# A change to a kernel

A Trainium2 kernel in raw Bass. Each change is traced through the code before it is run; then its result is given, and at the end why.

## The kernel

This version passes the check below. Parts that the changes do not touch are left out, as marked.

~~~python
import math
from contextlib import ExitStack
import concourse.bass as bass
from concourse import mybir
F32 = mybir.dt.float32
F32R = mybir.dt.float32r
BF16 = mybir.dt.bfloat16
ALU = mybir.AluOpType
ACT = mybir.ActivationFunctionType
AX = mybir.AxisListType
NB = 4
TOK = 256
CH = 2048
NI = 128
# ... lines 15 to 25 left out
        self.engine, self.made = engine, {}
    def wait_ge(self, sem, value):
        if value > self.made.get(sem.name, 0):
            self.engine.wait_ge(sem, value)
            self.made[sem.name] = value
def f32(ap):
    return ap.bitcast(F32)
COLS = {}
def _cols():
    at = 0
    for a in range(2):
        for name, n in (("ln_s", 2), ("ln_o", 2), ("bq", 16), ("bk", 16), ("bv", 16),
                        ("bias_k", 16), ("bias_v", 16)):
            COLS[name, a] = (at, n)
            at += n
    for m in range(3):
        for name, n in (("m_s", 2), ("m_o", 2), ("m_b1", 8)):
            COLS[name, m] = (at, n)
            at += n
    for name, n in (("l_s", 2), ("l_o", 2)):
        COLS[name, 1] = (at, n)
        at += n
    for l in (1, 2, 3):
        for name, n in (("qb", 2), ("kb", 2)):
            COLS[name, l] = (at, n)
            at += n
    return at
NCOL = _cols()
ROWS = {n: i for i, n in enumerate(("bo0", "bo1", "b2_0", "vb1", "ob1", "b2_1", "vb2", "ob2", "b2_2",
                                    "vb3", "ob3", "gamma", "beta"))}
NROW = len(ROWS)
# ... lines 57 to 68 stand in the diff
    return PIECE_AT["c", half, 1] + 1
def pieces_at(t, place):
    if t <= 14:
        k = 7 + 2 * t + place
        return [k] if k < 36 else []
    if 55 <= t <= 70:
        return [36 + 2 * (t - 55) + place]
    if 119 <= t <= 130:
        return [68 + 2 * (t - 119) + place]
    return []
def split_done(S, w, n):
    on_pool = sum(k in ON_POOL for k in range(n))
    w.wait_ge(S["dve_split"], n - on_pool)
    if on_pool:
        w.wait_ge(S["pool_split"], on_pool)
def mm3(pe, o, wh, wl, xh, xl, first, last, skip=False):
    pe.matmul(o, wh, xh, start=first, stop=False, skip_group_check=skip)
    pe.matmul(o, wh, xl, start=False, stop=False, skip_group_check=skip)
    return pe.matmul(o, wl, xh, start=False, stop=last, skip_group_check=skip)
def ln_stats(dve, w, S, tag, k, src, scr, rms=False):
    st, mv, rs = scr["st"], scr["mv"], scr["rs"]
    dve.bn_stats(st[:, 0, :], src[:, 0, :])
    dve.bn_stats(st[:, 1, :], src[:, 1, :]).then_inc(S[tag + "_stats"])
    w.wait_ge(S[tag + "_stats"], k + 1)
    dve.bn_aggr(mv[:, 0, :], st[:, 0, :])
    dve.bn_aggr(mv[:, 1, :], st[:, 1, :]).then_inc(S[tag + "_moments"])
    if rms:
        w.wait_ge(S[tag + "_moments"], k + 1)
        dve.tensor_tensor(rs[:, 0:2], mv[:, :, 0], mv[:, :, 0], ALU.mult).then_inc(S[tag + "_square"])
        w.wait_ge(S[tag + "_square"], k - 19)
        dve.tensor_tensor(mv[:, :, 1], mv[:, :, 1], rs[:, 0:2], ALU.add).then_inc(S[tag + "_power"])
def ln_rsqrt(pool, w, S, tag, k, scr, eps, neghalf, rms=False):
# ... lines 101 to 106 left out
    pool.tensor_scalar(rs[:, 2:4], mv[:, :, 1], eps, None, ALU.add).then_inc(S[tag + "_eps"])
    w.wait_ge(S[tag + "_eps"], k + 1)
    pool.tensor_tensor(rs[:, 4:6], rs[:, 2:4], neghalf, ALU.pow).then_inc(S[tag + "_rsqrt"])
def ln_norm(dve, w, S, tag, k, src, scr, rms=False):
    mv, rs, xn = scr["mv"], scr["rs"], scr["xn"]
    w.wait_ge(S[tag + "_rsqrt"], k + 1)
    for t in range(2):
        if rms:
            m = dve.tensor_scalar(xn[:, t, :], src[:, t, :], rs[:, 4 + t:5 + t], None, ALU.mult)
        else:
            m = dve.tensor_scalar(xn[:, t, :], src[:, t, :], mv[:, t, 0:1], rs[:, 4 + t:5 + t],
                                  ALU.subtract, ALU.mult)
# ... lines 119 to 122 left out
def turn4(pe, bank, src, ident):
    for d in range(2):
        for t in range(2):
            m = pe.transpose(bank[:, d * 256 + t * 128:d * 256 + t * 128 + 128],
# ... lines 127 to 153 left out
class Tiles:
    def __init__(self, memory):
        self.memory, self.places, self.at = memory, [], {}
    def __call__(self, name, shape, dt=F32, above=0):
        tile, place = self.memory.take(name, shape, dt, above)
        self.places.append(place)
        self.at.setdefault(name, place[0])
# ... lines 161 to 164 left out
class Common:
    def __init__(self, nc, top, dram):
        self.nc, self.dram = nc, dram
        self.S = Sems(nc, top)
# ... lines 169 to 172 left out
        self.W, self.slot = {}, {}
    def tiles(self):
        return Tiles(self.memory)
    def take_slots(self, names, above=0):
        for n in names:
            self.slot[n] = self.tiles()
            self.W[n] = self.slot[n](f"W{n}x", [128, 2 * CH], F32R, above)
# ... lines 180 to 187 left out
    def col(self, name, i, j=0, n=1):
        at = COLS[name, i][0] + j
        return self.cols[:, at:at + n]
def piece_sp(c, k):
    S, r, p = c.S, k % 4, PIECES[k]
    if k > 3:
        split_done(S, c.sp_w, k - 3)
    if p[0] == "c":
        src = c.dram["ctx"][128 * p[2]:128 * p[2] + 128, 512 * p[1]:512 * p[1] + 512]
    else:
        src = c.dram["wts"][p[1]][:, 512 * p[3]:512 * p[3] + 512]
    c.sp.dma_start(c.stage[:, r, :], src).then_inc(S[f"ld_piece{r}"], 16)
def piece_parts(c, k):
    p = PIECES[k]
    src = c.stage[:, k % 4, :]
    if p[0] == "c":
        cc = slice(512 * p[1], 512 * p[1] + 512)
        return src, c.CTh[:, p[2], cc], c.CTl[:, p[2], cc], 1.0
    _, chunk, slot, j = p
    scale = (SC if chunk < 16 else QSCALE.get(chunk, 1.0)) if j == 0 else 1.0
    w = c.W[slot]
    return src, w[:, 512 * j:512 * j + 512], w[:, CH + 512 * j:CH + 512 * j + 512], scale
def piece_act(c, k):
    S, w = c.S, c.act_w
    src, hi, lo, scale = piece_parts(c, k)
    w.wait_ge(S[f"ld_piece{k % 4}"], 16 * (k // 4 + 1))
    p = PIECES[k]
    if p[0] == "w" and 8 <= p[1] < 16:
        w.wait_ge(S["pe_w"], 48 + 2 * p[2] + 2)
    if p[0] == "w" and 16 <= p[1] < 22:
        w.wait_ge(S["pe_w"], 112 + 2 * p[2] + 2)
    if p[0] == "w" and p[1] == 23:
        w.wait_ge(S["t_st"], 64 + 3 * 32)
    if p[0] == "w" and p[1] == 24:
        w.wait_ge(S["h_c"], 8)
    if scale != 1.0:
        c.act.activation(hi, src, ACT.Identity, scale=scale).then_inc(S["act_split"])
    else:
        c.act.copy(hi, src).then_inc(S["act_split"])
def piece_dve(c, k):
    S, w = c.S, c.dve_w
    src, hi, lo, scale = piece_parts(c, k)
    w.wait_ge(S["act_split"], k + 1)
    if scale != 1.0:
        c.dve.scalar_tensor_tensor(out=lo, in0=src, scalar=scale, in1=f32(hi), op0=ALU.mult,
                                   op1=ALU.subtract).then_inc(S["dve_split"])
    else:
        c.dve.tensor_tensor(lo, src, f32(hi), ALU.subtract).then_inc(S["dve_split"])
def piece_pool(c, k):
    S, w = c.S, c.pool_w
    src, hi, lo, scale = piece_parts(c, k)
    w.wait_ge(S["act_split"], k + 1)
    c.pool.tensor_tensor(lo, src, f32(hi), ALU.subtract).then_inc(S["pool_split"])
class Mlp:
# ... lines 242 to 248 left out
    def take(self, c, above):
# ... lines 250 to 253 left out
        self.hTh, self.hTl = sb("mhTh", [128, 2, 512], F32R), sb("mhTl", [128, 2, 512], F32R)
# ... lines 255 to 258 left out
    def tokens(self, c, b):
        h, l = (c.hTh, c.hTl) if b < 2 else (self.hTh, self.hTl)
        x = slice((b % 2) * 256, (b % 2) * 256 + 256)
        return h[:, :, x], l[:, :, x]
    def moving(self, c, g, d):
        h, l = (c.hTh, c.hTl) if g == 0 else (self.hTh, self.hTl)
# ... lines 265 to 268 left out
    S, w = c.S, c.pe_w
# ... lines 270 to 279 left out
def mlp_ahead_dve(c, s, b, x):
    S, dve, w, m, scr = c.S, c.dve, c.dve_w, s.m, s.scr(c, b)
# ... lines 282 to 287 left out
    elif x == "scale":
        w.wait_ge(S["m_hT"], 4 * m + b + 1)
        for d in range(2):
            ps = s.M[b][:, d * 256:d * 256 + 256]
            if s.rms:
                z = dve.tensor_scalar(scr["xn"][:, d, :], ps, c.col("m_s", m, d), None, ALU.mult)
            else:
                z = dve.tensor_scalar(scr["xn"][:, d, :], ps, c.col("m_s", m, d), c.col("m_o", m, d), ALU.mult,
                                      ALU.add)
        z.then_inc(S["m_hf"])
    elif x == "parts":
        h, l = s.tokens(c, b)
        w.wait_ge(S["m_hhi"], 4 * m + b + 1)
        dve.tensor_tensor(l, scr["xn"][:], f32(h), ALU.subtract).then_inc(S["m_hlo"])
def mlp_sp(c, s, prev, nxt):
    sp, w, S = c.sp, c.sp_w, c.S
# ... lines 304 to 307 left out
    for i in sorted(s.pieces):
        for k in s.pieces[i]:
            piece_sp(c, k)
# ... lines 311 to 313 left out
def mlp_fc1(c, s, prev, i):
    S, pe, w, m = c.S, c.pe, c.pe_w, s.m
    g, f = i // 8, i % 8
    W = c.W[s.wa]
    split_done(S, w, chunk_done(16 + 3 * m, 2 + f // 4))
# ... lines 319 to 327 left out
    for d in range(2):
        o = d * 1024 + f * 128
        h, l = s.moving(c, g, d)
        z = mm3(pe, s.F[i % 2][:], W[:, o:o + 128], W[:, CH + o:CH + o + 128], h, l, d == 0, d == 1)
    z.then_inc(S["m_f1"])
def mlp_gelu(c, s, i):
    S, act, w, m = c.S, c.act, c.act_w, s.m
    I = 16 * m + i
    w.wait_ge(S["m_f1"], I + 1)
    w.wait_ge(S["m_gl"], I - 1)
    act.activation(s.G[:, i % 2, :], s.F[i % 2][:], s.gelu, bias=c.col("m_b1", m, i % 8)).then_inc(S["m_gelu"])
# ... lines 339 to 341 left out
def mlp_low(c, s, i):
    S, dve, w, I = c.S, c.dve, c.dve_w, 16 * s.m + i
    w.wait_ge(S["m_gh"], I + 1)
    w.wait_ge(S["m_f2"], I - 1)
    dve.tensor_tensor(s.GL[:, i % 2, :], s.G[:, i % 2, :], f32(s.GH[:, i % 2, :]), ALU.subtract).then_inc(S["m_gl"])
def mlp_pe(c, s, prev, nxt):
    S, pe, w, m = c.S, c.pe, c.pe_w, s.m
    cb = 17 + 3 * m
    def fc2(i):
        g, f = i // 8, i % 8
        W = c.W[s.wb]
        w.wait_ge(S["m_gl"], 16 * m + i + 1)
        split_done(S, w, chunk_done(cb, f // 2))
        if f == 0:
            if m == 0:
                w.wait_ge(S["dve_kl"], NI)
# ... lines 358 to 366 left out
        for t in range(4):
            z = mm3(pe, s.A2[g][t // 2][:, (t % 2) * 256:(t % 2) * 256 + 256],
                    s.GH[:, i % 2, t * 128:t * 128 + 128], s.GL[:, i % 2, t * 128:t * 128 + 128],
                    W[:, f * 256:f * 256 + 256], W[:, CH + f * 256:CH + f * 256 + 256],
# ... lines 371 to 389 left out
def mlp_act(c, s, prev, nxt):
    S, act, w, m = c.S, c.act, c.act_w, s.m
    before_end(c, w, prev)
    for i in range(17):
        if 2 <= i < 16:
            mlp_gelu(c, s, i)
        for k in s.pieces.get(i, ()):
            piece_act(c, k)
# ... lines 398 to 406 left out
def mlp_dve(c, s, prev, nxt):
    S, dve, w, m = c.S, c.dve, c.dve_w, s.m
    def residual(i):
        g = i // 8
        for b in (2 * g, 2 * g + 1):
# ... lines 412 to 414 left out
            dve.tensor_tensor(Xb, s.A2[g][b % 2][:].rearrange("p (a b) -> p a b", a=2), Xb, ALU.add
# ... lines 416 to 419 left out
    for i in range(17):
        if 1 <= i < 16:
            mlp_low(c, s, i)
        for k in s.pieces.get(i, ()):
            if k not in ON_POOL:
                piece_dve(c, k)
# ... lines 426 to 434 left out
def mlp_pool(c, s, prev, nxt):
    S, pool, w, m = c.S, c.pool, c.pool_w, s.m
    def out_bias(b):
        w.wait_ge(S["ln_xn"], s.ln + b + 1)
        w.wait_ge(S["ld_b2"], 16 * (m + 1))
        for t in range(2):
            z = pool.tensor_tensor(c.X[:, 2 * b + t, :], c.X[:, 2 * b + t, :], s.b2[:], ALU.add)
        z.then_inc(S["m_xb"])
    before_end(c, w, prev)
    for i in range(17):
# ... lines 445 to 447 left out
        for k in s.pieces.get(i, ()):
            if k in ON_POOL:
                piece_pool(c, k)
# ... lines 451 to 465 left out
def mlp_end(c, w, m):
    S = c.S
# ... lines 468 to 474 left out
    if m == 1:
        split_done(S, w, 96)
    if m == 2:
        split_done(S, w, 103)
# ... lines 479 to 482 left out
class Attn:
    def __init__(self, c, sb):
        self.QTh, self.QTl = sb("QTh", [128, 2, 256], F32R), sb("QTl", [128, 2, 256], F32R)
        self.KT = sb("KT", [128, 2, 2, 258], F32R)
        self.Vh, self.Vl = sb("Vh", [128, 2, 2, 256], F32R), sb("Vl", [128, 2, 2, 256], F32R)
        self.E = sb("E", [128, 3, 2, 258])
        self.PTh, self.PTl = sb("PTh", [128, 2, 256], F32R), sb("PTl", [128, 2, 256], F32R)
        self.OTh, self.OTl = sb("OTh", [128, 256], F32R), sb("OTl", [128, 256], F32R)
        self.nm, self.ls, self.rl = (sb(n, [128, 4, 2]) for n in ("nm", "ls", "rl"))
        self.U = sb("U", [128, 3, 2, 256])
        self.BK = sb("BK", [128, 16, 2, 2], F32R)
        self.bqs = sb("bqs", [128, 2, 16])
        self.bo = sb("bo", [128, 256])
        self.scr = c.scr
        self.accB, self.S0, self.S1, self.QKB, self.VB, self.PTB, self.OTB, self.MISC = c.B
def at_values(m):
    return m // 32, m % 8
def attn_sp(c, s):
    S, sp, w, dram = c.S, c.sp, c.sp_w, c.dram
    def load_x(b):
        sp.dma_start(c.X[:, 2 * b:2 * b + 2, :], dram["x"][b].rearrange("(t p) d -> p t d", p=128)
                     ).then_inc(S[f"ld_x{b}"], 16)
    def value_rows(m):
        a, p = at_values(m)
        w.wait_ge(S["dve_vb"], m - 2)
        sp.dma_start(s.U[:, m % 3], dram["vrows"][8 * a + p].rearrange("p (a b) -> p a b", a=2)
                     ).then_inc(S[f"ld_u{m % 3}"], 16)
    load_x(0)
    piece_sp(c, 0)
# ... lines 512 to 522 stand in the diff
        for place in range(2):
            for k in pieces_at(t, place):
                if k + 4 < 92:
                    piece_sp(c, k + 4)
        if t % 2 == 0 and t // 2 + 2 < NI // 2:
            value_rows(t // 2 + 2)
        if t in (1, 3, 5):
            load_x(t // 2 + 1)
        if t == 48:
            w.wait_ge(S["pool_xb"], 4)
            sp.dma_start(s.bo[:], dram["rows"][ROWS["bo1"]]).then_inc(S["ld_bo"], 16)
def attn_pe(c, s, nxt):
    S, pe, w = c.S, c.pe, c.pe_w
    def warm(n, bank):
        for _ in range(n):
            pe.matmul(bank[:, 0:256], c.units[:, 0:128], c.units[:], start=True, stop=True)
    def turn_x(n):
        w.wait_ge(S["ln_xn"], n + 1)
        w.wait_ge(S["ld_ident"], 16)
        w.wait_ge(S["dve_hf"], n)
        turn4(pe, s.MISC, s.scr["xn"], c.ident).then_inc(S["pe_hT"])
    def queries_keys(i):
        a, b, h = dec(i)
        ch, p, o = 8 * a + h // 2, h // 2, (h % 2) * 128
        n, W = 4 * a + b, c.W[h // 2]
        x = slice((n % 2) * 256, (n % 2) * 256 + 256)
        split_done(S, w, chunk_done(ch, 0))
        w.wait_ge(S["dve_hlo"], n + 1)
        w.wait_ge(S["dve_kl"], i)
        for d in range(2):
            at = d * 256 + o
            mm3(pe, s.QKB[:, 0:256], W[:, at:at + 128], W[:, CH + at:CH + at + 128],
                c.hTh[:, d, x], c.hTl[:, d, x], d == 0, d == 1)
        split_done(S, w, chunk_done(ch, 1))
        split_done(S, w, ctx_done(b // 2))
        for d in range(2):
# ... lines 559 to 564 stand in the diff
        p, t = h // 2, i % 2
        W = c.W[p]
        split_done(S, w, chunk_done(8 * a + p, 2))
        if t == 0:
            w.wait_ge(S["dve_v"], i // 2)
        for d in range(2):
            t0, at = b * 256 + t * 128, 1024 + d * 256
            m = mm3(pe, s.VB[:, t * 256:t * 256 + 256], c.CTh[:, d, t0:t0 + 128], c.CTl[:, d, t0:t0 + 128],
                    W[:, at:at + 256], W[:, CH + at:CH + at + 256], d == 0, d == 1)
        if t == 1:
            m.then_inc(S["pe_v"])
    def scores(i):
        j = i % 2
        w.wait_ge(S["dve_kl"], i + 1)
        w.wait_ge(S["pool_kcol"], i + 1)
        w.wait_ge(S["act_exp"], i)
        for t, bank in enumerate((s.S0, s.S1)):
            m = mm3(pe, bank[:, 0:258], s.QTh[:, j, t * 128:t * 128 + 128], s.QTl[:, j, t * 128:t * 128 + 128],
                    s.KT[:, j, 0, :], s.KT[:, j, 1, :], True, True)
        m.then_inc(S["pe_s"])
    def turn_p(i):
        w.wait_ge(S["pool_p"], i + 1)
        w.wait_ge(S["dve_pt"], i)
        for t in range(2):
            for k in range(2):
                m = pe.transpose(s.PTB[:, k * 256 + t * 128:k * 256 + t * 128 + 128],
                                 s.E[:, i % 3, t, k * 128:k * 128 + 128], c.ident[:])
        m.then_inc(S["pe_pT"])
    def attend(i):
        a, b, h = dec(i)
        j, o = (i // 2) % 2, (h % 2) * 128
        w.wait_ge(S["dve_pt"], i + 1)
        w.wait_ge(S["dve_v"], i // 2 + 1)
        w.wait_ge(S["dve_ot"], i)
        for k in range(2):
            m = mm3(pe, s.OTB[:, 0:256], s.Vh[:, j, k, o:o + 128], s.Vl[:, j, k, o:o + 128],
                    s.PTh[:, k, :], s.PTl[:, k, :], k == 0, k == 1)
        m.then_inc(S["pe_o"])
    def project(i):
        a, b, h = dec(i)
        n, p = i // 16, h // 2
        W, o = c.W[p], 1536 + (h % 2) * 256
        w.wait_ge(S["dve_ot"], i + 1)
# ... lines 608 to 613 stand in the diff
                    h == 0 and t == 0, h == 15, skip=True)
        m.then_inc(S["pe_w"])
# ... lines 616 to 628 stand in the diff
        if t in (NI + 1, NI + 2):
            mlp_fc1(c, nxt, None, t - NI - 1)
        if 3 <= t < NI + 3:
            attend(t - 3)
# ... lines 633 to 639 stand in the diff
            turn_x(t // 16 + 1)
        for b, x in AHEAD.get(t, ()):
            if x == "turn":
                if b == 0:
                    w.wait_ge(S["dve_hf"], 8)
                mlp_turn(c, nxt, b)
def attn_act(c, s, nxt):
    S, act, w = c.S, c.act, c.act_w
    def tokens_high(n):
        w.wait_ge(S["dve_hf"], n + 1)
        w.wait_ge(S["pe_qk"], 16 * (n - 1))
        act.copy(c.hTh[:, :, (n % 2) * 256:(n % 2) * 256 + 256], s.scr["xn"][:]).then_inc(S["act_hhi"])
    def queries_keys(i):
        a, b, h = dec(i)
        j = i % 2
        w.wait_ge(S["pe_qk"], i + 1)
        w.wait_ge(S["pe_s"], i - 1)
        w.wait_ge(S["dve_bqs"], 2)
# ... lines 658 to 663 stand in the diff
        w.wait_ge(S["dve_rl"], i - 3)
        for t, bank in enumerate((s.S0, s.S1)):
            w.wait_ge(S["dve_max"], 2 * i + t + 1)
            m = act.activation(s.E[:, i % 3, t, 0:257], bank[:, 0:257], ACT.Exp, bias=s.nm[:, r, t:t + 1],
                               accum_out=s.ls[:, r, t:t + 1])
        m.then_inc(S["act_exp"])
    def values(m):
        w.wait_ge(S["dve_vb"], m + 1)
        w.wait_ge(S["pe_o"], 2 * m - 2)
        act.copy(s.Vh[:, m % 2], s.VB[:]).then_inc(S["act_v"])
    def probs(i):
        w.wait_ge(S["pe_pT"], i + 1)
        w.wait_ge(S["pe_o"], i)
        act.copy(s.PTh[:], s.PTB[:]).then_inc(S["act_pt"])
    def heads_out(i):
        w.wait_ge(S["pe_o"], i + 1)
# ... lines 680 to 691 stand in the diff
        for k in pieces_at(t, 0):
# ... lines 693 to 699 stand in the diff
        for k in pieces_at(t, 1):
            piece_act(c, k)
        if t == NI + 1:
            w.wait_ge(S["neghalf"], 1)
            act.activation(c.tiny[:], c.neghalf, nxt.gelu)
        if 3 <= t < NI + 3:
            heads_out(t - 3)
        if 2 <= t < NI + 2:
            probs(t - 2)
        if t in (NI + 2, NI + 3):
            mlp_gelu(c, nxt, t - NI - 2)
        if t % 16 == 11 and t // 16 < 7:
            tokens_high(t // 16 + 1)
        for b, x in AHEAD.get(t, ()):
            if x == "parts":
                w.wait_ge(S["pe_qk"], 112 + 16 * b)
                mlp_high(c, nxt, b)
def attn_dve(c, s, nxt):
    S, dve, w = c.S, c.dve, c.dve_w
    xn = s.scr["xn"]
    def batch_x(n):
        return c.X[:, 2 * (n % 4):2 * (n % 4) + 2, :]
    def stats(n):
        if n < 4:
            w.wait_ge(S[f"ld_x{n}"], 16)
        else:
            w.wait_ge(S["dve_x"], n - 3)
        ln_stats(dve, w, S, "ln", n, batch_x(n), s.scr)
    def norm(n):
        w.wait_ge(S["dve_hlo"], n)
        ln_norm(dve, w, S, "ln", n, batch_x(n), s.scr)
    def scaled(n):
        a = n // 4
        w.wait_ge(S["pe_hT"], n + 1)
        w.wait_ge(S["ld_cols"], 16)
        for d in range(2):
            m = dve.tensor_scalar(xn[:, d, :], s.MISC[:, d * 256:d * 256 + 256], c.col("ln_s", a, d),
                                  c.col("ln_o", a, d), ALU.mult, ALU.add)
        m.then_inc(S["dve_hf"])
    def tokens_low(n):
        w.wait_ge(S["act_hhi"], n + 1)
        x = slice((n % 2) * 256, (n % 2) * 256 + 256)
        dve.tensor_tensor(c.hTl[:, :, x], xn[:], f32(c.hTh[:, :, x]), ALU.subtract).then_inc(S["dve_hlo"])
    def maxima(i):
        r = i % 4
        w.wait_ge(S["pe_s"], i + 1)
        w.wait_ge(S["act_exp"], i - 3)
        for t, bank in enumerate((s.S0, s.S1)):
            dve.tensor_reduce(s.nm[:, r, t:t + 1], bank[:, 0:257], AX.X, ALU.max, negate=True
                              ).then_inc(S["dve_max"])
    def queries_keys(i):
        a, b, h = dec(i)
        j = i % 2
        w.wait_ge(S["act_qk"], i + 1)
        dve.scalar_tensor_tensor(out=s.QTl[:, j, :], in0=s.QKB[:, 0:256], scalar=s.bqs[:, a, h:h + 1],
                                 in1=f32(s.QTh[:, j, :]), op0=ALU.add, op1=ALU.subtract)
# ... lines 756 to 761 stand in the diff
        w.wait_ge(S["pool_u"], m + 1)
        dve.tensor_tensor(vb, vb, s.U[:, m % 3, 0].unsqueeze(1).broadcast_to([128, 2, 256]), ALU.add
                          ).then_inc(S["dve_vb"])
    def values(m):
        w.wait_ge(S["act_v"], m + 1)
        dve.tensor_tensor(s.Vl[:, m % 2], s.VB[:].rearrange("p (a b) -> p a b", a=2), f32(s.Vh[:, m % 2]),
                          ALU.subtract).then_inc(S["dve_v"])
    def sums(i):
        r = i % 4
        w.wait_ge(S["act_exp"], i + 1)
        w.wait_ge(S["pool_p"], i - 3)
        dve.reciprocal(s.rl[:, r, :], s.ls[:, r, :]).then_inc(S["dve_rl"])
    def probs(i):
        w.wait_ge(S["act_pt"], i + 1)
        dve.tensor_tensor(s.PTl[:], s.PTB[:].rearrange("p (a b) -> p a b", a=2), f32(s.PTh[:]), ALU.subtract
                          ).then_inc(S["dve_pt"])
    def heads_out(i):
        a, b, h = dec(i)
        w.wait_ge(S["act_ot"], i + 1)
        dve.scalar_tensor_tensor(out=s.OTl[:], in0=s.OTB[:, 0:256], scalar=c.col("bias_v", a, h), in1=f32(s.OTh[:]),
                                 op0=ALU.add, op1=ALU.subtract).then_inc(S["dve_ot"])
    def residual(n):
        w.wait_ge(S["pe_w"], 16 * n + 16)
        w.wait_ge(S["pool_xb"], n + 1)
        dve.tensor_tensor(batch_x(n), s.accB[:].rearrange("p (a b) -> p a b", a=2), batch_x(n), ALU.add
                          ).then_inc(S["dve_x"])
    def key_biases(a):
        if a == 0:
            dve.memset(f32(s.BK[:]), 0.0).then_inc(S["dve_bk0"])
            w.wait_ge(S["dve_bk0"], 1)
        else:
            w.wait_ge(S["pool_kcol"], 64)
        dve.tensor_copy(s.BK[:, :, 0, 0], c.col("bias_k", a, 0, 16)).then_inc(S["dve_bk1"])
        w.wait_ge(S["dve_bk1"], a + 1)
        dve.tensor_tensor(s.BK[:, :, 1, 0], c.col("bias_k", a, 0, 16), f32(s.BK[:, :, 0, 0]), ALU.subtract
                          ).then_inc(S["dve_bk"])
    stats(0)
    norm(0)
    piece_dve(c, 0)
    w.wait_ge(S["ld_cols"], 16)
# ... lines 802 to 825 stand in the diff
                values_less(t // 2)
            sums(t)
        for k in pieces_at(t, 1):
            if k not in ON_POOL:
                piece_dve(c, k)
        if t == NI + 3:
            mlp_low(c, nxt, 0)
        if t >= 4 and (t - 4) % 16 == 15:
            residual((t - 4) // 16)
        if 3 <= t < NI + 3:
            heads_out(t - 3)
        if 2 <= t < NI + 2:
            probs(t - 2)
        if t // 16 < 7:
            n = t // 16 + 1
            if t % 16 == 7:
                stats(n)
            if t % 16 == 8:
                norm(n)
            if t % 16 == 10:
                scaled(n)
            if t % 16 == 11:
                tokens_low(n)
        if t == 62:
            key_biases(1)
        for b, x in AHEAD.get(t, ()):
            mlp_ahead_dve(c, nxt, b, x)
def attn_pool(c, s, nxt):
    S, pool, w = c.S, c.pool, c.pool_w
    def rsqrt(n):
        ln_rsqrt(pool, w, S, "ln", n, s.scr, 1e-5, c.neghalf)
    def out_bias(n):
        b = n % 4
        w.wait_ge(S["ln_xn"], n + 1)
        w.wait_ge(S["ld_bo"], 16 * (n // 4 + 1))
        for t in range(2):
            m = pool.tensor_tensor(c.X[:, 2 * b + t, :], c.X[:, 2 * b + t, :], s.bo[:], ALU.add)
        m.then_inc(S["pool_xb"])
    def key_column(i):
        a, b, h = dec(i)
        w.wait_ge(S["pe_s"], i - 1)
        w.wait_ge(S["dve_bk"], a + 1)
        pool.tensor_copy(s.KT[:, i % 2, :, 256:258], f32(s.BK[:, h])).then_inc(S["pool_kcol"])
    def value_rows(m):
        w.wait_ge(S[f"ld_u{m % 3}"], 16 * (m // 3 + 1))
        pool.tensor_tensor(s.U[:, m % 3, 0], s.U[:, m % 3, 0], s.U[:, m % 3, 1], ALU.subtract).then_inc(S["pool_u"])
    def probs(i):
        r = i % 4
        w.wait_ge(S["dve_rl"], i + 1)
        for t in range(2):
            m = pool.tensor_scalar(s.E[:, i % 3, t, 0:256], s.E[:, i % 3, t, 0:256], s.rl[:, r, t:t + 1], None,
# ... lines 877 to 882 stand in the diff
        if t + 1 < NI:
            key_column(t + 1)
        for place in range(2):
            for k in pieces_at(t, place):
                if k in ON_POOL:
                    piece_pool(c, k)
        if t < NI:
            probs(t)
        if t % 2 == 0 and t // 2 + 1 < NI // 2:
            value_rows(t // 2 + 1)
        if t // 16 < 7:
            if t % 16 == 7:
                rsqrt(t // 16 + 1)
            if t % 16 == 11:
                out_bias(t // 16 + 1)
        if t == 2:
            out_bias(0)
        for b, x in AHEAD.get(t, ()):
            if x == "stats":
                mlp_rsqrt(c, nxt, b)
def attn_end(c, w):
    S = c.S
    w.wait_ge(S["pe_w"], NI)
    w.wait_ge(S["act_split"], 92)
    w.wait_ge(S["act_ot"], NI)
    split_done(S, w, 92)
    w.wait_ge(S["dve_x"], 8)
    w.wait_ge(S["pool_p"], NI)
RING = {1: (3, 3), 2: (2, 2), 3: (2, 2)}
# ... lines 912 to 927 left out
IN_LAYER = {1: {0: ["mask", "k0", "k1", "th", "res", "tl", "kh", "kl"], 1: ["maskrow", "k_out"],
# ... lines 929 to 950 left out
class Heads:
    def __init__(self, c, l, sl, n_x, Y, above):
        self.above = above
        self.l, self.W, self.n_x, self.Y = l, c.W[sl], n_x, Y
# ... lines 955 to 1030 left out
    def preps(self, n):
        if not 0 <= n < self.T:
            return []
        at = self.chosen(n // self.TB + 1, IN_LAYER[self.l].get(n % self.TB, ()))
        return [(b, x) for b, x in at if b > 0]
# ... lines 1036 to 1072 left out
    def at(self, pair, y, rows):
# ... lines 1074 to 1080 left out
    S = c.S
# ... lines 1082 to 1110 left out
        before = order[order.index(x) - 1]
    elif b:
        before, k, b = HELD[l][min(b - 1, 1)][-1], k - 1, b - 1
# ... lines 1114 to 1128 left out
def heads_prep_sp(c, s, b, x):
    S, sp, w, dram, l = c.S, c.sp, c.sp_w, c.dram, s.l
# ... lines 1131 to 1163 left out
    elif x == "mask_out":
        w.wait_ge(S["mask_row"], s.pk(b) + 1)
        slot_free("k")
        for y in range(2):
            at = 64 * y + 3 * d
            sp.dma_start(f32(s.K[r][at:at + 1]), f32(s.mrow[0:s.KP, j, :])).then_inc(S[f"dma_mask{j}"], 16)
# ... lines 1170 to 1192 left out
def heads_prep_pe(c, s, b, x):
    S, pe, w, l, W, ps = c.S, c.pe, c.pe_w, s.l, s.W, s.PB
    hTh, hTl, ctx = c.hTh[:, :, 0:256], c.hTl[:, :, 0:256], slice(b * 256, b * 256 + 256)
    def weights():
        for j in range(3 if l == 3 else 4):
            split_done(S, w, chunk_done(s.ch, j))
    def project(at, rh, rl, m, ps=s.PB):
        for e in range(2):
            o = at(m, e)
            z = mm3(pe, ps[:, m * 256:m * 256 + 256], W[:, o:o + 128], W[:, CH + o:CH + o + 128],
# ... lines 1203 to 1206 left out
    def values(lh, ll, t0, t):
        wd = s.nkv * s.d
        for e in range(2):
            o = 1024 + e * 256 if l != 3 else 1152 + e * 64
            k = slice(t0 + t * 128, t0 + t * 128 + 128)
            z = mm3(pe, ps[:, t * 256:t * 256 + wd], lh[:, e, k], ll[:, e, k], W[:, o:o + wd],
                    W[:, CH + o:CH + o + wd], e == 0, e == 1)
# ... lines 1214 to 1228 left out
    elif x in ("q0", "q1"):
# ... lines 1230 to 1232 left out
        z = project(lambda m, e: e * 256 + m * 128, hTh, hTl, int(x[1]))
        if x == "q1":
            z.then_inc(S["pq"])
    elif x in ("k0", "k1"):
        weights()
        prep_bank_free(s, w, S, b, "k")
        z = project(k_at, c.CTh[:, :, ctx], c.CTl[:, :, ctx], int(x[1]))
        if x == "k1" or l == 3:
            z.then_inc(S["pk"])
    elif x in ("v0", "v1"):
        weights()
        prep_bank_free(s, w, S, b, "v")
        z = values(c.CTh, c.CTl, b * 256, int(x[1]))
        if x == "v1":
            z.then_inc(S["pe_v0"])
    elif x in ("x0", "x1"):
# ... lines 1249 to 1251 left out
        z = project(k_at, hTh, hTl, int(x[1]), s.x_bank(b))
        if x == "x1":
            z.then_inc(S["px"])
    elif x in ("v2", "v3"):
        prep_bank_free(s, w, S, b, "w")
        w.wait_ge(S["h_lo"], s.pk(b) + 1)
        z = values(hTh, hTl, 0, int(x[1]) - 2)
        if x == "v3":
            z.then_inc(S["pe_v1"])
def heads_prep_act(c, s, b, x):
    S, act, w, l = c.S, c.act, c.act_w, s.l
    hTh = c.hTh[:, :, 0:256]
    def high(name, idx, bias, P, rows, n, ps=s.PB):
        w.wait_ge(S["p" + name], idx + 1)
        split_done(S, w, STAGED[l])
        w.wait_ge(S["dma_h" + name], 64 * (b if name == "x" else s.spreads(b)))
        for m in range(n):
            z = act.activation(P[0:rows, m, :], ps[0:rows, m * 256:m * 256 + 256], ACT.Identity, bias=bias(m))
# ... lines 1270 to 1278 left out
    if x == "th" and l == 1:
        w.wait_ge(S["h_hf"], b + 1)
        tokens_free()
        act.copy(hTh, c.scr["xn"][:]).then_inc(S["h_hi"])
    elif x == "th":
        w.wait_ge(S["h_T"], s.pk(b) + 1)
        tokens_free()
        act.copy(hTh, s.x_bank(b)[:].rearrange("p (a b) -> p a b", a=2)).then_inc(S["h_hi"])
# ... lines 1287 to 1289 left out
    elif x == "kh":
        rows = 64 if l == 3 else 128
        high("k", s.pk(b), lambda m: c.col("kb", l, m)[0:rows], s.kh, rows, s.nm_t)
    elif x == "xh":
        high("x", b, lambda m: c.col("kb", l, m), s.xh, 128, 2, s.x_bank(b))
def heads_prep_dve(c, s, b, x):
    S, dve, w, l, d, nh = c.S, c.dve, c.dve_w, s.l, s.d, s.nh
    j, Xb, hTh, hTl = b % 2, c.X[:, 2 * b:2 * b + 2, :], c.hTh[:, :, 0:256], c.hTl[:, :, 0:256]
    def low(name, idx, bias, H, L, rows, n, ps=s.PB):
        w.wait_ge(S["h" + name], idx + 1)
        w.wait_ge(S["dma_l" + name], 32 * (b if name == "x" else s.spreads(b)))
        for m in range(n):
            z = dve.scalar_tensor_tensor(out=L[0:rows, m, :], in0=ps[0:rows, m * 256:m * 256 + 256], scalar=bias(m),
                                         in1=f32(H[0:rows, m, :]), op0=ALU.add, op1=ALU.subtract)
        z.then_inc(S["l" + name])
    def values(half):
# ... lines 1306 to 1310 left out
        for t in range(2):
            z = dve.tensor_tensor(s.V[r][:, 2 * half + t, :, 0:d],
                                  s.PB[:, t * 256:t * 256 + wd].rearrange("p (h d) -> p h d", d=d),
                                  s.vb[:, 0:wd].rearrange("p (h d) -> p h d", d=d), ALU.add)
        z.then_inc(S[f"v{half}"])
    if x == "maskparts":
# ... lines 1317 to 1322 left out
        dve.scalar_tensor_tensor(out=s.MTl[:, j, :], in0=raw, scalar=BIG, in1=f32(s.MTh[:, j, :]), op0=ALU.max,
                                 op1=ALU.subtract).then_inc(S["mask_low"])
# ... lines 1325 to 1329 left out
    elif x == "scale":
        w.wait_ge(S["h_T"], b + 1)
        for e in range(2):
            z = dve.tensor_scalar(c.scr["xn"][:, e, :], s.PB[:, e * 256:e * 256 + 256], c.col("l_s", 1, e),
                                  c.col("l_o", 1, e), ALU.mult, ALU.add)
        z.then_inc(S["h_hf"])
    elif x == "tl":
        w.wait_ge(S["h_hi"], s.pk(b) + 1)
        src = c.scr["xn"][:] if l == 1 else s.x_bank(b)[:].rearrange("p (a b) -> p a b", a=2)
        dve.tensor_tensor(hTl, src, f32(hTh), ALU.subtract).then_inc(S["h_lo"])
    elif x == "ql":
        low("q", s.pk(b), lambda m: s.qbs[:, m:m + 1], s.qh, s.ql, 128, 2)
    elif x == "kl":
        rows = 64 if l == 3 else 128
        if b == 0:
            dve.tensor_scalar(s.qbs[:], c.col("qb", l, 0, 2), QSCALE[s.ch], None, ALU.mult).then_inc(S["qbs"])
        low("k", s.pk(b), lambda m: c.col("kb", l, m)[0:rows], s.kh, s.kl, rows, s.nm_t)
    elif x == "xl":
        low("x", b, lambda m: c.col("kb", l, m), s.xh, s.xl, 128, 2, s.x_bank(b))
# ... lines 1349 to 1354 left out
def heads_prep_pool(c, s, b, x):
    S, pool, w, l, j = c.S, c.pool, c.pool_w, s.l, b % 2
# ... lines 1357 to 1367 left out
    elif x == "res":
# ... lines 1369 to 1373 left out
        for t in range(2):
            z = pool.tensor_tensor(s.Y[:, 2 * b + t, :], c.X[:, 2 * b + t, :], s.ob[:], ALU.add)
        z.then_inc(S["h_xb"])
def heads_post_pe(c, s, b, x):
    S, pe, w, l, W = c.S, c.pe, c.pe_w, s.l, s.W
# ... lines 1379 to 1395 left out
    elif x in ("c0", "c1"):
# ... lines 1397 to 1399 left out
        for e in range(2):
            o = oo + e * 256
            z = mm3(pe, s.MB[:, t * 256:t * 256 + 256], s.OTh[:, e, t * 128:t * 128 + 128],
                    s.OTl[:, e, t * 128:t * 128 + 128], W[:, o:o + 256], W[:, CH + o:CH + o + 256], e == 0, e == 1)
# ... lines 1404 to 1406 left out
    S, w = c.S, c.act_w
# ... lines 1408 to 1411 left out
def heads_post_dve(c, s, b, x):
    S, dve, w, d, nh = c.S, c.dve, c.dve_w, s.d, s.nh
# ... lines 1414 to 1424 left out
    elif x == "otl":
        w.wait_ge(S["h_oth"], s.pk(b) + 1)
        w.wait_ge(S["h_c"], s.pk(b))
        dve.tensor_tensor(s.OTl[:], s.MB[:].rearrange("p (a b) -> p a b", a=2), f32(s.OTh[:]), ALU.subtract
                          ).then_inc(S["h_otl"])
    elif x == "y":
# ... lines 1431 to 1433 left out
        dve.tensor_tensor(Yb, s.MB[:].rearrange("p (a b) -> p a b", a=2), Yb, ALU.add).then_inc(S["h_y"])
# ... lines 1435 to 1440 left out
def heads_post_pool(c, s, b, x):
    S, pool, w = c.S, c.pool, c.pool_w
# ... lines 1443 to 1451 left out
    elif x == "fout":
# ... lines 1453 to 1455 left out
        pool.tensor_tensor(Yo[:, 0, :], Yo[:, 0, :], s.bet[:], ALU.add)
        pool.tensor_tensor(Yo[:, 1, :], Yo[:, 1, :], s.bet[:], ALU.add).then_inc(S["f_out"])
def close_pe(c, s):
    S, pe, w, W, P = c.S, c.pe, c.pe_w, s.W, s.pk(3)
# ... lines 1460 to 1466 left out
    for t, bank in enumerate((s.MB, s.RB)):
        for g in range(4):
            z = pe.transpose(bank[:, g * 128:g * 128 + 128], s.OS[:, 1, 4 + g, t * 128:t * 128 + 128], c.ident[:])
# ... lines 1470 to 1478 left out
    for t in range(2):
        w.wait_ge(S["h_otl"], P + 1 + t)
        for e in range(2):
            o, k = 512 + e * 256, slice(t * 128, t * 128 + 128)
            z = mm3(pe, s.SB[t][:, 0:256], s.OTh[:, e, k], s.OTl[:, e, k], W[:, o:o + 256], W[:, CH + o:CH + o + 256],
# ... lines 1484 to 1486 left out
    S, w, P = c.S, c.act_w, s.pk(3)
# ... lines 1488 to 1492 left out
def close_dve(c, s):
    S, dve, w, d, P = c.S, c.dve, c.dve_w, s.d, s.pk(3)
# ... lines 1495 to 1504 left out
    def low(t):
        k = slice(t * 128, t * 128 + 128)
        w.wait_ge(S["h_oth"], P + 1 + t)
        dve.tensor_tensor(s.OTl[:, :, k], (s.PB, s.RB)[t][:, 0:256].rearrange("p (a b) -> p a b", a=2),
                          f32(s.OTh[:, :, k]), ALU.subtract).then_inc(S["h_otl"])
    def moments(t):
        X = s.Y[:, 6 + t, :]
        w.wait_ge(S["h_c"], P + 1 + t)
        w.wait_ge(S["h_xb"], P + 1)
        dve.tensor_tensor(X, s.SB[t][:, 0:256], X, ALU.add).then_inc(S["h_y"])
# ... lines 1515 to 1519 left out
    def centred(t):
        w.wait_ge(S["ld_gam"], 16)
        w.wait_ge(S["st_out1"], 16)
        dve.scalar_tensor_tensor(out=s.Yo[:, 1, t, :], in0=s.Y[:, 6 + t, :], scalar=mv[:, t, 0:1], in1=s.gam[:],
                                 op0=ALU.subtract, op1=ALU.mult).then_inc(S["f_centred"])
    def scaled(t):
# ... lines 1526 to 1528 left out
        dve.scalar_tensor_tensor(out=s.Yo[:, 1, t, :], in0=s.Yo[:, 1, t, :], scalar=rs[:, 4 + t:5 + t], in1=s.bet[:],
                                 op0=ALU.mult, op1=ALU.add).then_inc(S["f_out"])
# ... lines 1531 to 1542 left out
def close_pool(c, s):
    S, pool, w = c.S, c.pool, c.pool_w
    mv, rs = c.scr["mv"], c.scr["rs"]
    for t in range(2):
        w.wait_ge(S["ln_moments"], 28 + t)
        pool.tensor_scalar(rs[:, 2 + t:3 + t], mv[:, t, 1:2], 1e-6, None, ALU.add).then_inc(S["ln_eps"])
# ... lines 1549 to 1551 left out
    S, sp, w = c.S, c.sp, c.sp_w
# ... lines 1553 to 1555 left out
def heads_sp(c, s):
    S, sp, w, dram, l = c.S, c.sp, c.sp_w, c.dram, s.l
# ... lines 1558 to 1561 left out
    for n in range(s.steps()):
        for b, x in s.preps(n):
            heads_prep_sp(c, s, b, x)
        if l == 2 and n == 3 * s.TB:
            spread_done(c, w, 2)
            for k in PIECES_AT[2].values():
                piece_sp(c, k)
# ... lines 1569 to 1577 left out
def heads_pe(c, s, nxt):
    S, pe, w, l = c.S, c.pe, c.pe_w, s.l
# ... lines 1580 to 1589 left out
    def by_query(n, es=(0, 1)):
        p, u, y = s.unit(n)
        q, r = p % s.P, p // s.P % s.NR
        at = s.at(q, y, s.R)
        bank = s.SB[n % len(s.SB)]
        w.wait_ge(S["t_mx"], s.o["mx"] + (n - len(s.SB) + 1) * (2 if l == 3 else 1))
        if l == 2:
            pe.matmul(bank[:], s.Q[r][at, q, u * 128:u * 128 + 128], s.K[r][at, q, :], start=True, stop=True
                      ).then_inc(S["t_s"])
            return
        for e in es:
            z = pe.matmul(bank[:, 256 * e:256 * e + 256], s.Q[r][at, q // s.blocks, 128 * e:128 * e + 128],
                          s.K[r][at, q // s.rp, :], start=True, stop=True)
        if 1 in es:
            z.then_inc(S["t_s"])
    def by_key(n, e):
        p, u, y = s.unit(n)
        q, r, g = p % s.P, p // s.P % s.NR, 2 * p // s.G
        at, o = s.at(q, y, s.R + 2), (2 * u + e) * 128
# ... lines 1609 to 1612 left out
        z = pe.matmul(s.STB[y][:, 256 * e:256 * e + 256], s.K[r][at, q // s.rp, o:o + 128], s.Q[r][at, q // s.blocks, :],
# ... lines 1614 to 1616 left out
    def add_mask(n):
        b, bank = n // (s.WD * s.TB), s.STB[n % 2]
        w.wait_ge(S["mask_low"], b + 1)
        w.wait_ge(S["ident_r"], 1)
        pe.matmul(bank[:], s.identR[:], s.MTh[:, b % 2, :], start=False, stop=False, skip_group_check=True)
        pe.matmul(bank[:], s.identR[:], s.MTl[:, b % 2, :], start=False, stop=True, skip_group_check=True
# ... lines 1623 to 1681 left out
    def ones(bank, times):
        for _ in range(times):
            pe.matmul(bank[:].rearrange("p (a b) -> p a b", a=2), c.units[:, 0:128],
# ... lines 1685 to 1712 left out
def heads_act(c, s, nxt):
    S, act, w, l = c.S, c.act, c.act_w, s.l
# ... lines 1715 to 1736 left out
    for n in range(s.steps()):
# ... lines 1738 to 1764 left out
        for k in s.pieces_at(n):
            piece_act(c, k)
# ... lines 1767 to 1770 left out
def heads_dve(c, s, nxt):
    S, dve, w, l = c.S, c.dve, c.dve_w, s.l
    def maxima(n):
# ... lines 1774 to 1776 left out
        nm, bank = s.nm[:, g % 4, h, :], s.SB[n % len(s.SB)]
        w.wait_ge(S["t_np"], s.o["g"] + g - 3)
        w.wait_ge(S["t_s"], s.o["s"] + n + 1)
        if l == 1:
            dve.tensor_reduce(nm, bank[:].rearrange("p (a b) -> p a b", a=2), AX.X, ALU.max, negate=True
                              ).then_inc(S["t_mx"])
        elif l == 2:
            dve.tensor_reduce(nm[:, u:u + 1], bank[:], AX.X, ALU.max, negate=True).then_inc(S["t_mx"])
        else:
            j = i // s.nh % 2
            w.wait_ge(S[f"ld_m3{j}"], 16 * (i // s.nh // 2 + 1))
            for e in range(2):
                w.wait_ge(S["t_mx"], s.o["mx"] + 2 * i + e - 3)
                dve.tensor_tensor_reduce(out=s.Em[:, (2 * i + e) % 4], in0=bank[:, e * 256:e * 256 + 256],
                                         in1=s.M3[:, j, e, :], scale=-1.0, scalar=3.4e38, op0=ALU.add,
                                         op1=ALU.min, accum_out=nm[:, e:e + 1]).then_inc(S["t_mx"])
    mlp_end(c, w, l - 1)
    for n in range(s.steps()):
# ... lines 1795 to 1803 left out
        for k in s.pieces_at(n):
            piece_dve(c, k)
# ... lines 1806 to 1809 left out
def heads_pool(c, s, nxt):
    S, pool, w, l = c.S, c.pool, c.pool_w, s.l
    def maxima_parts(g):
# ... lines 1813 to 1818 left out
        pool.tensor_tensor(low, nm, f32(high), ALU.subtract).then_inc(S["t_np"])
    def maxima_rows(g):
# ... lines 1821 to 1827 left out
        for y in range(2):
            at = 64 * y + s.R
            pool.dma_start(f32(s.Q[b % s.NR][at:at + 2, pair:pair + n, :]),
# ... lines 1831 to 1850 left out
def program(nc, x_in, ctx_in, mask1, mask2, mask3, mask3t, wts, cols_in, rows_in, vrows, ident_in, out):
    dram = {"x": x_in, "ctx": ctx_in, "mask1": mask1, "mask2": mask2, "mask3": mask3, "mask3t": mask3t, "wts": wts,
            "cols": cols_in, "rows": rows_in, "vrows": vrows, "ident": ident_in, "out": out}
    with ExitStack() as top:
        c = Common(nc, top, dram)
        S, sb = c.S, c.tiles()
# ... lines 1857 to 1863 left out
        c.hTh, c.hTl = sb("hTh", [128, 2, 512], F32R), sb("hTl", [128, 2, 512], F32R)
        c.scr = ln_scratch(sb, "")
        c.CTh, c.CTl = sb("CTh", [128, 2, NB * TOK], F32R), sb("CTl", [128, 2, NB * TOK], F32R)
        c.take_slots((5, 2, 3, 4, 0, 1, 6, 7))
        c.B = [top.enter_context(nc.psum_tensor(f"bank{i}", [128, 512], F32)) for i in range(8)]
# ... lines 1869 to 1876 left out
        mlps[0].take(c, (tiles.at["QTh"], tiles.at["KT"], tiles.at["U"]))
# ... lines 1878 to 1883 left out
        for l in (1, 2, 3):
            m = mlps[l - 1]
            n_x = {1: ("m_x", 1), 2: ("m_x", 5), 3: ("m_x", 9)}[l]
            h = Heads(c, l, 2 if l == 1 else 5, n_x, Y if l == 2 else c.X,
                      m.sb.at["GH"] + 4096 if l == 1 else 0)
# ... lines 1889 to 1903 left out
            if l == 1:
                c.give_part(2, (0, 1536, CH, CH + 1536))
# ... lines 1906 to 1909 left out
                nxt.take(c, (late.at["Y"] + 8192,) * 3)
            if l == 2:
                c.take_slots((7,), h.main.at["Q"])
# ... lines 1913 to 1915 left out
                nxt.take(c, (h.main.at["Q"],) * 3)
# ... lines 1917 to 1922 left out
def layouts(i):
# ... lines 1924 to 1961 left out
    for a in (1, 2):
        for n in (f"ln{a}_scale", f"ln{a}_offset", f"bq{a}", f"bk{a}", f"bv{a}", f"bias_k{a}", f"bias_v{a}"):
# ... lines 1964 to 2006 left out
~~~

## The check

Each version is built for the chip and then run in the instruction-level simulator with its race detector on. The run must end, and the outputs must be finite and agree with the reference within bounds. A version can fail by a data race, a semaphore race, a deadlock, NaN or inf, wrong values, a read of memory that it has not written, or a refusal by the build. The simulator fills memory that was never written with NaN and refuses most reads of bytes that still belong to an earlier tile. The race detector takes semaphore waits and drains, with what follows from them, as order. Queue order serves between TensorE's matmuls and transposes, except in the row-tile case below; on another engine it does not order a compute instruction's write after an earlier compute instruction's read, whatever the distance. It also counts as data races, when nothing orders them, two engines on one PSUM bank and 32-partition quadrant, reads included; two matmuls from different row tiles of one tiling mode into one bank and quadrant; and two Pool instructions in which different Q7 cores both read or both write the same 16 partitions, the cores being counted from each operand's start partition. A wait on an engine's compute instruction covers its earlier compute instructions. Most reads of SBUF or PSUM bytes last written under another tensor's name are refused, padding included.

## Change 1, to the kernel above

~~~diff
--- before.py
+++ after.py
@@ -57,12 +57,14 @@
 QSCALE = {18: 0.25, 21: 1.0 / 16.0, 24: 8.0 ** -0.5}
 SLOT = {**{c: c % 8 for c in range(16)}, 16: 0, 17: 1, 18: 2, 19: 3, 20: 4, 21: 5, 22: 6, 23: 7, 24: 5}
 PIECES = [("c", 0, d) for d in range(2)]
-PIECES += [("w", c, SLOT[c], j) for c in range(8) for j in range(4)]
+PIECES += [("w", 0, 0, 1), ("w", 0, 0, 0), ("w", 0, 0, 2), ("w", 1, 1, 0), ("w", 1, 1, 1), ("w", 0, 0, 3),
+           ("w", 1, 1, 2), ("w", 1, 1, 3)]
+PIECES += [("w", c, SLOT[c], j) for c in range(2, 8) for j in range(4)]
 PIECES += [("c", 1, d) for d in range(2)]
 PIECES += [("w", c, SLOT[c], j) for c in range(8, 24) for j in range(4)]
 PIECES += [("w", 24, SLOT[24], j) for j in range(3)]
 PIECE_AT = {p: k for k, p in enumerate(PIECES)}
-ON_POOL = {*range(9, 92, 2), 92, 93, 94, 95, 101}
+ON_POOL = {1, *range(9, 92, 2), 92, 93, 94, 95, 101}
 def chunk_done(c, j):
     return PIECE_AT["w", c, SLOT[c], j] + 1
 def ctx_done(half):
@@ -512,11 +514,13 @@
     sp.dma_start(c.ident[:], dram["ident"]).then_inc(S["ld_ident"], 16)
     piece_sp(c, 1)
     sp.dma_start(c.cols[:], dram["cols"]).then_inc(S["ld_cols"], 16)
-    for k in range(2, 4):
+    for k in range(2, 5):
         piece_sp(c, k)
     value_rows(0)
+    for k in range(5, 8):
+        piece_sp(c, k)
     value_rows(1)
-    for k in range(4, 11):
+    for k in range(8, 11):
         piece_sp(c, k)
     sp.dma_start(s.bo[:], dram["rows"][ROWS["bo0"]]).then_inc(S["ld_bo"], 16)
     for t in range(NI + 4):
@@ -559,6 +563,24 @@
             at = 512 + d * 256 + o
             m = mm3(pe, s.QKB[:, 256:512], W[:, at:at + 128], W[:, CH + at:CH + at + 128],
                     c.CTh[:, d, b * 256:b * 256 + 256], c.CTl[:, d, b * 256:b * 256 + 256], d == 0, d == 1)
+        m.then_inc(S["pe_qk"])
+    def first_keys(i):
+        W, bank = c.W[0], (s.QKB, s.accB)[i]
+        split_done(S, w, chunk_done(0, 1))
+        split_done(S, w, ctx_done(0))
+        for d in range(2):
+            at = 512 + d * 256 + 128 * i
+            m = mm3(pe, bank[:, 256:512], W[:, at:at + 128], W[:, CH + at:CH + at + 128], c.CTh[:, d, 0:256],
+                    c.CTl[:, d, 0:256], d == 0, d == 1)
+        m.then_inc(S["pe_k01"])
+    def first_queries(i):
+        W, bank = c.W[0], (s.QKB, s.accB)[i]
+        split_done(S, w, chunk_done(0, 0))
+        w.wait_ge(S["dve_hlo"], 1)
+        for d in range(2):
+            at = d * 256 + 128 * i
+            m = mm3(pe, bank[:, 0:256], W[:, at:at + 128], W[:, CH + at:CH + at + 128], c.hTh[:, d, 0:256],
+                    c.hTl[:, d, 0:256], d == 0, d == 1)
         m.then_inc(S["pe_qk"])
     def values(i):
         a, b, h = dec(i)
@@ -608,6 +630,7 @@
         split_done(S, w, chunk_done(8 * a + p, 3))
         if h == 0:
             w.wait_ge(S["dve_x"], n)
+            w.wait_ge(S["dve_kl"], 2)
         for t in range(2):
             m = mm3(pe, s.accB[:, t * 256:t * 256 + 256], s.OTh[:, t * 128:t * 128 + 128],
                     s.OTl[:, t * 128:t * 128 + 128], W[:, o:o + 256], W[:, CH + o:CH + o + 256],
@@ -616,13 +639,15 @@
     w.wait_ge(S["units"], 1)
     warm(30, s.QKB)
     turn_x(0)
-    warm(34, s.QKB)
-    queries_keys(0)
-    warm(18, s.OTB)
+    warm(16, s.QKB)
+    first_keys(0)
+    first_keys(1)
+    first_queries(0)
+    first_queries(1)
     for t in range(NI + 4):
         if t < NI:
             scores(t)
-        if t + 1 < NI:
+        if 2 <= t + 1 < NI:
             queries_keys(t + 1)
         if t >= 4:
             project(t - 4)
@@ -633,7 +658,7 @@
         if t < NI:
             values(t)
         if t < 3:
-            warm((11, 12, 8)[t], s.OTB)
+            warm((10, 12, 8)[t], s.OTB)
         if 2 <= t < NI + 2:
             turn_p(t - 2)
         if t % 16 == 9 and t // 16 < 7:
@@ -658,6 +683,15 @@
         act.activation(s.QTh[:, j, :], s.QKB[:, 0:256], ACT.Identity, bias=s.bqs[:, a, h:h + 1])
         act.activation(s.KT[:, j, 0, 0:256], s.QKB[:, 256:512], ACT.Identity, bias=c.col("bk", a, h)
                        ).then_inc(S["act_qk"])
+    def first_keys(i):
+        w.wait_ge(S["pe_k01"], i + 1)
+        act.activation(s.KT[:, i, 0, 0:256], (s.QKB, s.accB)[i][:, 256:512], ACT.Identity, bias=c.col("bk", 0, i)
+                       ).then_inc(S["act_k01"])
+    def first_queries(i):
+        w.wait_ge(S["pe_qk"], i + 1)
+        w.wait_ge(S["dve_bqs"], 2)
+        act.activation(s.QTh[:, i, :], (s.QKB, s.accB)[i][:, 0:256], ACT.Identity, bias=s.bqs[:, 0, i:i + 1]
+                       ).then_inc(S["act_qk"])
     def exps(i):
         r = i % 4
         w.wait_ge(S["pe_pT"], i - 2)
@@ -680,12 +714,15 @@
         w.wait_ge(S["pe_w"], i)
         a, b, h = dec(i)
         act.activation(s.OTh[:], s.OTB[:, 0:256], ACT.Identity, bias=c.col("bias_v", a, h)).then_inc(S["act_ot"])
-    for k in range(2):
+    for k in range(3):
         piece_act(c, k)
     tokens_high(0)
-    for k in range(2, 4):
-        piece_act(c, k)
-    queries_keys(0)
+    piece_act(c, 3)
+    w.wait_ge(S["ld_cols"], 16)
+    first_keys(0)
+    first_keys(1)
+    first_queries(0)
+    first_queries(1)
     for k in range(4, 7):
         piece_act(c, k)
     for t in range(NI + 4):
@@ -693,7 +730,7 @@
             piece_act(c, k)
         if t % 2 == 0 and 0 < t <= NI:
             values(t // 2 - 1)
-        if t + 1 < NI:
+        if 2 <= t + 1 < NI:
             queries_keys(t + 1)
         if t < NI:
             exps(t)
@@ -756,6 +793,15 @@
         dve.scalar_tensor_tensor(out=s.KT[:, j, 1, 0:256], in0=s.QKB[:, 256:512], scalar=c.col("bk", a, h),
                                  in1=f32(s.KT[:, j, 0, 0:256]), op0=ALU.add, op1=ALU.subtract
                                  ).then_inc(S["dve_kl"])
+    def first_keys(i):
+        w.wait_ge(S["act_k01"], i + 1)
+        dve.scalar_tensor_tensor(out=s.KT[:, i, 1, 0:256], in0=(s.QKB, s.accB)[i][:, 256:512],
+                                 scalar=c.col("bk", 0, i), in1=f32(s.KT[:, i, 0, 0:256]), op0=ALU.add,
+                                 op1=ALU.subtract)
+    def first_queries(i):
+        w.wait_ge(S["act_qk"], i + 1)
+        dve.scalar_tensor_tensor(out=s.QTl[:, i, :], in0=(s.QKB, s.accB)[i][:, 0:256], scalar=s.bqs[:, 0, i:i + 1],
+                                 in1=f32(s.QTh[:, i, :]), op0=ALU.add, op1=ALU.subtract).then_inc(S["dve_kl"])
     def values_less(m):
         vb = s.VB[:].rearrange("p (a b) -> p a b", a=2)
         w.wait_ge(S["pe_v"], m + 1)
@@ -802,24 +848,28 @@
     for a in range(2):
         dve.tensor_scalar(s.bqs[:, a, :], c.col("bq", a, 0, 16), SC, None, ALU.mult).then_inc(S["dve_bqs"])
     scaled(0)
-    piece_dve(c, 1)
+    piece_dve(c, 2)
     tokens_low(0)
-    for k in range(2, 4):
-        piece_dve(c, k)
+    piece_dve(c, 3)
     key_biases(0)
     w.wait_ge(S["dve_bqs"], 2)
-    queries_keys(0)
-    for k in range(4, 7):
-        piece_dve(c, k)
+    first_keys(0)
+    first_keys(1)
+    first_queries(0)
+    first_queries(1)
+    piece_dve(c, 4)
     for t in range(NI + 4):
         if t < NI:
             maxima(t)
+        if t == 0:
+            for k in range(5, 7):
+                piece_dve(c, k)
         if t % 2 == 0 and 0 < t <= NI:
             values(t // 2 - 1)
         for k in pieces_at(t, 0):
             if k not in ON_POOL:
                 piece_dve(c, k)
-        if t + 1 < NI:
+        if 2 <= t + 1 < NI:
             queries_keys(t + 1)
         if t < NI:
             if t % 2 == 1:
@@ -877,6 +927,7 @@
                                    ALU.mult)
         m.then_inc(S["pool_p"])
     rsqrt(0)
+    piece_pool(c, 1)
     key_column(0)
     value_rows(0)
     for t in range(NI + 4):
~~~

### Trace

1. The hunks, in order.
- `PIECES`: pieces 2 to 9 become w0j1, w0j0, w0j2, w1j0, w1j1, w0j3, w1j2, w1j3. `ON_POOL` gains 1.
- SP: `value_rows(0)` moves behind piece 4 and `value_rows(1)` behind piece 7.
- PE: new `first_keys(i)` writes columns 256:512 of `(s.QKB, s.accB)[i]` and increments `pe_k01`. New `first_queries(i)` writes columns 0:256 of the same banks and increments `pe_qk`.
- PE `project`: an added wait `dve_kl` 2 at h == 0.
- PE start: 16 warm matmuls, then keys 0, keys 1, queries 0, queries 1. `queries_keys` starts at 2.
- ACT: new `first_keys` and `first_queries`, increments `act_k01` and `act_qk`. Pieces 0, 1, 2 now precede `tokens_high(0)`.
- DVE: new `first_keys` and `first_queries`, the latter incrementing `dve_kl`. Piece 1 leaves, and pieces 5 and 6 move behind `maxima(0)`.
- Pool: `piece_pool(c, 1)` after `rsqrt(0)`.

2. Does the piece accounting still hold? DVE runs 0, 2, 3, 4, 5, 6, then `pieces_at(0, 0)` = 7 and `pieces_at(0, 1)` = 8, which is ascending. Pool runs 1, 9, 11 and so on.
For `chunk_done(0, 1)` = 3, `split_done` asks for dve_split 2 (pieces 0 and 2) and pool_split 1. For `chunk_done(0, 0)` = 4 it asks for dve_split 3 and pool_split 1. Both counts name the right pieces.
Chunk 2 still begins at k = 10, so odd k from 9 onward in the weight blocks still has odd j. Piece 1 is context with scale 1.0, and `piece_pool` applies no scale, so its value is right.

3. Can staging or SP block? Piece 4 waits for dve_split 1. Piece 5 reuses stage slot 1 and waits n = 2: dve_split 1, pool_split 1. Piece 7 waits n = 4: dve_split 3, met by DVE pieces 0, 2, 3, all before `first_keys`.
Piece 8 waits for dve_split 4, which `piece_dve(c, 4)` gives after `first_queries(1)`. Piece 9 needs 5 and piece 10 needs 6, given after `maxima(0)`. `maxima(0)` needs `pe_s` 1, whose `scores(0)` needs `dve_kl` 1 and `pool_kcol` 1. Neither needs pieces 8 to 10.
Pool's `value_rows(0)` needs ld_u0, which SP issues after piece 4. This chain closes without a cycle.

4. Does the opening block on the other engines? ACT pieces 0 to 2 need only their loads, then `tokens_high(0)` needs `dve_hf` 1. DVE `scaled(0)` precedes `piece_dve(c, 2)`, so that is available. DVE `tokens_low(0)` needs `act_hhi` 1, and DVE piece 3 needs act_split 4.
PE `first_keys(0)` needs dve_split 2 and pool_split 1. PE `first_queries(0)` needs dve_split 3 and dve_hlo 1. ACT `first_keys` needs `pe_k01`, and DVE's needs `act_k01`. No engine waits on a later instruction of a waiter, so no deadlock appears here.

5. Is bank QKB handed over safely between keys and queries? PE issues, for i = 0:
`m = mm3(pe, bank[:, 256:512], ...)` then `m.then_inc(S["pe_k01"])`.
ACT answers with `w.wait_ge(S["pe_k01"], i + 1)` and reads `(s.QKB, s.accB)[i][:, 256:512]`. For i = 0 that is QKB, as soon as pe_k01 reaches 1.
PE meanwhile proceeds through `first_keys(1)` on accB and reaches `first_queries(0)`, which writes `bank[:, 0:256]` of QKB. Both halves lie in one 2 KiB bank, all four quadrants.
What holds that write back? The two waits are `split_done(S, w, chunk_done(0, 0))` and `w.wait_ge(S["dve_hlo"], 1)`.

6. Do those waits imply the ACT read is complete? dve_split 3 comes from DVE piece 3, which waited for act_split 4, made by `piece_act(c, 3)`. In ACT's program that activation stands before `first_keys(0)`, so the wait covers only work before the read.
No PE wait names act_k01, act_qk or dve_kl before `first_queries(0)`. In the other direction, ACT's key read waits only for pe_k01 1, which precedes the query matmuls.
The query write and the ACT read are therefore unordered on one bank and quadrant. The Trainium skill's PSUM page says that disjoint columns do not help: TensorE writing while ScalarE reads the same bank and quadrant is a collision, with wrong data for the reader.

7. Does DVE add the same fault? DVE `first_keys(0)` waits for `act_k01` 1 and reads QKB[256:512]. PE's query write to QKB is unordered with it too.
ACT `first_queries(0)` waits for pe_qk 1 and dve_bqs 2, neither of which follows DVE's key read. So ACT and DVE may also both read QKB at once, and the same pairs exist on accB for i = 1. The removed `queries_keys(0)` had one `pe_qk` after both halves, ACT then DVE behind it, so this overlap is new.

8. Does accumulation survive? Each mm3 pair in `first_keys` is closed before `first_queries` starts, and TensorE keeps order, so clearing the bank's bits with `start` loses no partial sum. The data of the keys stay in place.

9. Are the operands of `scores(0)` and `scores(1)` complete? `dve_kl` i + 1 comes from DVE `first_queries(i)`. Earlier DVE work covers KT low, and act_qk behind it covers QTh and KT high. The key column comes from `pool_kcol`. The slots are i = 0 and 1, and `queries_keys(2)` waits for dve_kl 2 before touching QKB.

10. Is accB released before `project(0)`? That runs at t = 4, with `w.wait_ge(S["dve_kl"], 2)` called before its matmuls. DVE's query read of accB is the instruction that makes 2, and ACT's reads precede it through act_qk. The later handover is closed, unlike the one in step 5.

11. Weighing: counts, staging, deadlock and values on an undisturbed schedule look sound. The unordered pair of PE `first_queries(0)` writing QKB and ACT `first_keys(0)` reading QKB exists on every schedule, since no semaphore path joins them, and it comes before the main loop. The ACT/DVE reads of one bank rank behind it. The forecast is a data race report on PSUM bank QKB.

Verdict before the run: it fails with a data race (chance of passing: 4 in 100).

### Result

The version failed with a data race.

~~~text
PsumBankConflict: PSUM bank conflict (core 0): PE WRITE(bank3) and the earlier Activation READ(bank3) both use PSUM bank 3, partitions 0-31, and nothing orders them: the earlier instruction is Activation instruction #6 and engine PE is only synchronized with Activation instructions through #5.
Prior Instruction I-6613 : ACT Activation wait:S[s_pe_k01]>=1 out=[dt.float32r@KT_26_76_set:[[1032, 128], [1, 256]]] in=[dt.float32@bank3_set+256:[[512, 128], [1, 256]], dt.float32@cols_3_51_set+20:[[220, 128], [1, 1]], 1, 0] func=ActivationFunctionType.Identity  update:S[s_act_k01]++1
Current Instruction I-484 :  PE Matmult wait:S[s_dve_hlo]>=1 out=[dt.float32@bank3_set:[[512, 128], [1, 256]]] in=[dt.float32r@hTh_8_56_set:[[1024, 128], [1, 256]], dt.float32r@W0x_20_68_set:[[4096, 128], [1, 128]]] start_tensor_calc=True stop_tensor_calc=False tile_size=(128, 128) tile_position=(0, 0) 
~~~

## Trying a fix

Steps 5 and 6 found this fault: PE writes bank3, columns 0:256, while `I-6613`, Activation #6, reads 256:512 and PE is ordered only through #5. Steps 7's accB and ACT/DVE pairs are the same slip. Queries need banks of their own; OTB and PTB are unused then, and `scores` waits release both.

~~~diff
--- before.py
+++ after.py
@@ -575,5 +575,5 @@
         m.then_inc(S["pe_k01"])
     def first_queries(i):
-        W, bank = c.W[0], (s.QKB, s.accB)[i]
+        W, bank = c.W[0], (s.OTB, s.PTB)[i]
         split_done(S, w, chunk_done(0, 0))
         w.wait_ge(S["dve_hlo"], 1)
@@ -691,5 +691,5 @@
         w.wait_ge(S["pe_qk"], i + 1)
         w.wait_ge(S["dve_bqs"], 2)
-        act.activation(s.QTh[:, i, :], (s.QKB, s.accB)[i][:, 0:256], ACT.Identity, bias=s.bqs[:, 0, i:i + 1]
+        act.activation(s.QTh[:, i, :], (s.OTB, s.PTB)[i][:, 0:256], ACT.Identity, bias=s.bqs[:, 0, i:i + 1]
                        ).then_inc(S["act_qk"])
     def exps(i):
@@ -801,5 +801,5 @@
     def first_queries(i):
         w.wait_ge(S["act_qk"], i + 1)
-        dve.scalar_tensor_tensor(out=s.QTl[:, i, :], in0=(s.QKB, s.accB)[i][:, 0:256], scalar=s.bqs[:, 0, i:i + 1],
+        dve.scalar_tensor_tensor(out=s.QTl[:, i, :], in0=(s.OTB, s.PTB)[i][:, 0:256], scalar=s.bqs[:, 0, i:i + 1],
                                  in1=f32(s.QTh[:, i, :]), op0=ALU.add, op1=ALU.subtract).then_inc(S["dve_kl"])
     def values_less(m):
~~~

Four opening results get four banks, each read by ACT and then DVE. The warm matmuls on OTB follow `scores(0)`, which waits for `dve_kl` 1; `turn_p(0)` on PTB follows `scores(1)`, which waits for 2. QKB and accB are rewritten after `dve_kl` 2. No count changes and no wait is added, so a deadlock is unlikely. The remaining risk is a fault elsewhere in the reordered opening that the first report hid. Chance of passing: 90 in 100.

The patched version passed the check.

The pass confirms that OTB and PTB are free for the opening queries and that the old bank pairs were the only fault the check met; the patched version was not run on a chip. The patch cures the fault and adds no order. It keeps the overlap of key eviction and query matmuls, at the price of two more banks in the opening. The other place is a PE wait in `first_queries` for DVE's `first_keys`, which would need an increment there and give up that overlap within each bank. No run tested the OTB and PTB choices singly.

## Why change 1 failed

The deciding rule is the check's and the Trainium skill's PSUM page's: two engines on one bank and quadrant need an order, even at disjoint columns. In the passing kernel `queries_keys(0)` wrote both halves before its single `pe_qk`, and the next write to that bank waited for `dve_kl`.

On a chip the overlap, when it occurs, raises `PSUM_COLLISION` and can corrupt the keys, per the PSUM page; not run.

The trace in hindsight. Steps 5 and 6 decided it: the waits that they list reach only the ACT instruction before the key read. Recounted: ACT runs pieces 0, 1 and 2, `tokens_high(0)` and piece 3, so the key read is its sixth instruction. The second fault of step 7, ACT `first_queries(0)` against DVE `first_keys(0)` on QKB, and its twin on accB, is not in the patched version, since the queries now sit in OTB and PTB.

The pass supports the closings of steps 2 to 4 and 9 on piece counts, deadlock and the operands of the scores, because the patched version keeps the lines that they rest on. Step 10 is supported for the key reads of accB; its query read has moved to PTB. The pass does not test step 8 for the opening, since keys and queries no longer share a bank there; that step rests on the rule that `start` clears bits and not data.

To carry over. When a change splits one PSUM hand-over into two signals on the same bank, check that the producer's second write is ordered with the consumers' reads of the first part, and that reads of the two parts by different engines are ordered with each other, since disjoint columns of a bank and quadrant do not separate engines.
